# A change to a kernel

A Trainium2 kernel in raw Bass. Each change is traced through the code before it is run; then its result is given, and at the end why.

## The inputs

From the reference program:

~~~python
kernel_name = 'mk_early_fusion_d1_tok_img1024_r4_8daf4b'
~~~

The reference program's inputs, by name, type and shape:

~~~text
x: float32 [32, 3, 96, 96]
txt: float32 [32, 32, 256]
L0_tok_ln1_g: float32 [768]
L0_tok_ln1_b: float32 [768]
L0_tok_W_proj: float32 [768, 256]
L0_tok_b_proj: float32 [256]
L0_tok_ln2_g: float32 [256]
L0_tok_ln2_b: float32 [256]
L0_tok_cls_token: float32 [1, 1, 256]
L0_tok_pos_emb: float32 [1, 37, 256]
L0_attn_q_w: float32 [16, 64, 256]
L0_attn_q_b: float32 [16, 1, 64]
L0_attn_k_w: float32 [16, 64, 256]
L0_attn_k_b: float32 [16, 1, 64]
L0_attn_v_w: float32 [16, 64, 256]
L0_attn_v_b: float32 [16, 1, 64]
L0_attn_l_w: float32 [256, 1024]
L0_attn_l_b: float32 [1, 256]
L0_ffn_w_g: float32 [256, 8]
L0_ffn_c_fc: float32 [8, 256, 1024]
L0_ffn_c_proj: float32 [8, 1024, 256]
~~~

## The kernel

This version passes the check below. Parts that the changes do not touch are left out, as marked.

~~~python
from contextlib import ExitStack
import concourse.bass as bass
from concourse import mybir
F32 = mybir.dt.float32
F32R = mybir.dt.float32r
BF16 = mybir.dt.bfloat16
I32 = mybir.dt.int32
U32 = mybir.dt.uint32
ALU = mybir.AluOpType
ACT = mybir.ActivationFunctionType
AX = mybir.AxisListType.X
BATCH, SEQ, D = 32, 69, 256
NPATCH, NTXT, PD = 36, 32, 768
HEADS, HD = 16, 64
NEXP, FF, TOPK = 8, 1024, 2
TOKENS = BATCH * SEQ
CAP = TOPK * 5 * TOKENS // (4 * NEXP)
CAP += CAP % 2
EPS = 1e-5
SCALE = HD ** -0.5
KD = D // 128
# ... lines 22 to 29 stand in the diff
GROUPS = BATCH // BPG
GT = BPG * SEQ
TPG = 3
TR = GT // TPG
TILES = GROUPS * TPG
NQKV = 3 * PAIRS
UNITS = 2 * BPG
UH = HEADS // 2
UP = UH // 2
ROW = D + 1 + NEXP
NSLOT = NEXP * CAP
XR = CAP // 6
XT = CAP // XR
# ... lines 43 to 59 stand in the diff
    def of(self, f):
        if self.k is None:
            return f(self.i)
        return self.k * (f(self.i + self.span) - f(self.i)) + f(self.i)
def sweep(eng, body, n, head, tail, span):
    for i in range(head):
        body(Step(i))
    with eng.Fori(0, (n - head - tail) // span) as k:
        for i in range(head, head + span):
            body(Step(i, k, span))
    for i in range(n - tail, n):
        body(Step(i))
def wait(eng, sem, step, f):
    assert step.k is None or f(step.i) >= 0
    if step.k is not None or f(step.i) > 0:
        eng.wait_ge(sem, step.of(f))
def wait_apart(eng, sem, step, f):
    wait(eng, sem, step, f)
    if step.k is not None:
        eng.nop(nofuse=True)
def bank_uses():
    order = [("xt", 0, c) for c in range(KD)] + [("qkv", 0, c) for c in range(NQKV)]
    for g in range(GROUPS + 1):
# ... lines 83 to 85 left out
def qkv_of(u):
    first = (0, 0, 5, 8, 12, 15, 19, 22, NQKV)
    return range(first[u], first[u + 1])
def group_uses(g, u):
# ... lines 90 to 95 left out
    if g + 1 < GROUPS:
        if u == 0:
            uses += [("xt", g + 1, c) for c in range(KD)]
        uses += [("qkv", g + 1, c) for c in qkv_of(u)]
    return uses
# ... lines 101 to 107 stand in the diff
        def sb(name, shape, dt=F32, stack=ctx):
            return stack.enter_context(nc.sbuf_tensor(name, shape, dt))
        def sem(name):
            return ctx.enter_context(nc.semaphore(name))
        pair = [ctx.enter_context(nc.psum_tensor(f"pair{i}", [128, 2, 512], F32)) for i in range(2)]
        shared = [ctx.enter_context(nc.psum_tensor(f"shared{i}", [128, 512], F32)) for i in range(2)]
        vt_ps = ctx.enter_context(nc.psum_tensor("vt_ps", [128, 512], F32))
        ct_ps = ctx.enter_context(nc.psum_tensor("ct_ps", [128, 512], F32))
        ident = sb("ident", [128, 128])
        rows = sb("rows", [TR, TILES, ROW])
        xg = [sb(f"xg{i}", [XR, XT, ROW]) for i in range(2)]
        pos_sb = sb("pos_sb", [TR, TPG, D])
# ... lines 120 to 122 left out
        half = sb("half", [128, TPG])
# ... lines 124 to 127 left out
        bmem = ctx.enter_context(ExitStack())
        wq_hi = sb("wq_hi", [128, KD, NQKV * 128], F32R, bmem)
        wq_lo = sb("wq_lo", [128, KD, NQKV * 128], F32R, bmem)
        wl_hi = sb("wl_hi", [128, PAIRS, D], F32R, bmem)
        wl_lo = sb("wl_lo", [128, PAIRS, D], F32R, bmem)
        qkv = [sb(f"qkv{i}", [128, NQKV, GT], F32, bmem) for i in range(2)]
        ctx_hi = sb("ctx_hi", [128, PAIRS, GT], F32R, bmem)
        ctx_lo = sb("ctx_lo", [128, PAIRS, GT], F32R, bmem)
# ... lines 136 to 157 stand in the diff
        wl_raw = flat0[:, 0:PAIRS * D].rearrange("p (k n) -> p k n", k=PAIRS)
        at = PAIRS * D
        wp_raw = flat0[:, at:at + KP * D].rearrange("p (k n) -> p k n", k=KP)
        at += KP * D
        patch = [flat0[:, at + i * PD:at + (i + 1) * PD] for i in range(2)]
        at += 2 * PD
# ... lines 164 to 166 left out
        with ExitStack() as smem:
            xT_hi = sb("xT_hi", [128, KD, GT], F32R, smem)
            xT_lo = sb("xT_lo", [128, KD, GT], F32R, smem)
            expo = [sb(f"expo{i}", [SEQ, UH, SEQ], F32, smem) for i in range(2)]
            vals = [sb(f"vals{i}", [SEQ, UH, HD], F32, smem) for i in range(2)]
            top = sb("top", [SEQ, UH], F32, smem)
            zsum = sb("zsum", [SEQ, UH], F32, smem)
            zinv = sb("zinv", [SEQ, UH], F32, smem)
            yT = sb("yT", [128, KD, GT], F32, smem)
            x2T = sb("x2T", [128, KD, GT], F32, smem)
            xn = sb("xn", [TR, TPG, D], F32, smem)
            h2 = sb("h2", [TR, TPG, D], F32, smem)
            n_stat = sb("n_stat", [TR, TPG, 6], F32, smem)
            n_mv = sb("n_mv", [TR, TPG, 2], F32, smem)
            n_rs = sb("n_rs", [TR, TPG], F32, smem)
            m_stat = sb("m_stat", [TR, TPG, 6], F32, smem)
            m_mv = sb("m_mv", [TR, TPG, 2], F32, smem)
            m_rs = sb("m_rs", [TR, TPG], F32, smem)
        bmem.close()
        with ExitStack() as cmem:
# ... lines 187 to 190 left out
            first = sb("first", [TR, TOPK, TILES], F32, cmem)
# ... lines 192 to 214 left out
            yrow = [sb(f"yrow{i}", [XR, XT, D], F32, cmem) for i in range(2)]
        s_const, s_wp, s_small, s_wll = (sem(n) for n in ("s_const", "s_wp", "s_small", "s_wll"))
        s_wql = [sem(f"s_wql{i}") for i in range(2)]
        s_patch = [sem(f"s_patch{i}") for i in range(2)]
        s_pos, s_ident, s_wq_lo2, s_x2c = (sem(n) for n in ("s_pos", "s_ident", "s_wq_lo2", "s_x2c"))
# ... lines 220 to 227 stand in the diff
        s_z_ln, s_zmul = sem("s_z_ln"), sem("s_zmul")
        s_wq_hi, s_wq_lo, s_wl_hi, s_wl_lo = (sem(n) for n in ("s_wq_hi", "s_wq_lo", "s_wl_hi", "s_wl_lo"))
        s_full = [sem(f"s_full{i}") for i in range(2)]
        s_free = [sem(f"s_free{i}") for i in range(2)]
        s_h, s_n_ln, s_xn, s_xT_hi, s_xT_lo, s_qkv = (sem(n) for n in ("s_h", "s_n_ln", "s_xn", "s_xT_hi", "s_xT_lo", "s_qkv"))
        s_vt, s_score, s_top, s_sub, s_exp, s_zs, s_zi, s_val, s_ctx, s_c_hi, s_c_lo = (
            sem(n) for n in ("s_vt", "s_score", "s_top", "s_sub", "s_exp", "s_zs", "s_zi", "s_val", "s_ctx", "s_c_hi", "s_c_lo"))
        s_yT, s_h2, s_m_ln, s_x2, s_x2T, s_logit, s_h2_out = (
            sem(n) for n in ("s_yT", "s_h2", "s_m_ln", "s_x2", "s_x2T", "s_logit", "s_h2_out"))
        s_pool, s_masks, s_route, s_gap, s_egap, s_rank_ps, s_fill, s_sent = (
            sem(n) for n in ("s_pool", "s_masks", "s_route", "s_gap", "s_egap", "s_rank_ps", "s_fill", "s_sent"))
        s_fcl, s_pjl, s_fc_hi, s_fc_lo, s_pj_hi, s_pj_lo = (
            sem(n) for n in ("s_fcl", "s_pjl", "s_fc_hi", "s_fc_lo", "s_pj_hi", "s_pj_lo"))
        s_xg = [sem(f"s_xg{i}") for i in range(2)]
        s_xe, s_xe_hi, s_xe_lo, s_mid, s_gelu, s_act_hi, s_act_lo, s_y, s_yrow, s_added = (
            sem(n) for n in ("s_xe", "s_xe_hi", "s_xe_lo", "s_mid", "s_gelu", "s_act_hi", "s_act_lo", "s_y", "s_yrow", "s_added"))
        def use(kind, step, shift, c):
            bank = USE[(kind, step.i + shift, c)][0]
            return bank, lambda i: USE[(kind, i + shift, c)][1]
        def f32(ap):
            return ap.bitcast(F32)
        def piece(st):
            c = st.of(lambda i: (i - 2) * PIECE)
            return slice(c, c + PIECE) if st.k is None else bass.ds(c, PIECE)
        block = ctx.enter_context(nc.Block())
        @block.sync
        def _(sp):
            sp.dma_start(wp_raw, w_proj.rearrange("(k p) n -> p k n", p=128)).then_inc(s_wp, 16)
            sp.dma_start(patch[0], patches[0]).then_inc(s_patch[0], 16)
# ... lines 257 to 259 left out
            sp.dma_start(g2_sb[:, :], ln2_g.broadcast_to([128, D])).then_inc(s_small, 16)
            sp.dma_start(b2_sb[:, :], ln2_b.broadcast_to([128, D])).then_inc(s_small, 16)
            sp.dma_start(zb_sb[:, :], b_proj.broadcast_to([128, D])).then_inc(s_small, 16)
            sp.dma_start(patch[1], patches[1]).then_inc(s_patch[1], 16)
# ... lines 264 to 310 stand in the diff
                sp.dma_start(out_tile[:, bass.ds(g * TPG, TPG), :], h2[:, :, :]).then_inc(s_h2_out, 16)
            def load_fc(e):
                sp.dma_start(raw_fc[:, :, :], c_fc[e].rearrange("o (k p) n -> p (o k) n", p=128)).then_inc(s_fcl, 16)
            def load_pj(e):
                sp.dma_start(raw_pj[:, :, :], c_proj[e].rearrange("o (k p) n -> p (o k) n", p=128)).then_inc(s_pjl, 16)
            def load_slots(e, p):
                sp.dma_start(xg[p][:, :, :],
                             slots_dram[bass.ds(e * CAP, CAP), :].rearrange("(t p) n -> p t n", p=XR))\
                  .then_inc(s_xg[p], 16)
            bank, n = USE[("logit", GROUPS - 1, 0)]
            sp.wait_ge(s_full[bank], n)
            sp.wait_ge(s_c_lo, UNITS * GROUPS)
            sp.wait_ge(s_free[0], USE[("logit", GROUPS - 1, 0)][1] - 1)
            load_fc(slice(0, 1))
            load_pj(slice(0, 1))
            sp.wait_ge(s_sent, 16 * TOPK * TILES)
            load_slots(0, 0)
            def stage_d(st):
                if st.i + 1 < NEXP:
                    nxt = st.of(lambda i: i + 1)
                    if st.i >= 1:
                        wait_apart(sp, s_added, st, lambda i: 16 * XT * i)
                    load_slots(nxt, (st.i + 1) % 2)
                    wait_apart(sp, s_fc_lo, st, lambda i: 4 * (i + 1))
                    load_fc(bass.ds(nxt, 1))
                    wait_apart(sp, s_pj_lo, st, lambda i: 4 * (i + 1))
                    load_pj(bass.ds(nxt, 1))
            sweep(sp, stage_d, NEXP, 1, 1, 2)
            sp.wait_ge(s_h2_out, 16 * GROUPS)
            sp.wait_ge(s_added, 16 * XT * NEXP)
        @block.gpsimd
        def _(pool):
            pool.memset(half[:, :], -0.5).then_inc(s_half, 1)
            pool.memset(pos_sb[:, :, :], 0.0).then_inc(s_pool, 1)
# ... lines 345 to 355 left out
                      allow_small_or_imprecise_dtypes=True).then_inc(s_masks, 1)
            pool.iota(base[:, :, :], pattern=[[CAP, NEXP], [0, TOPK * TILES]], base=FAR, channel_multiplier=0,
                      allow_small_or_imprecise_dtypes=True).then_inc(s_masks, 1)
# ... lines 359 to 364 stand in the diff
                if st.i >= 2:
                    p = st.i % 2
                    wait(pool, s_zn, st, lambda i: i - 1)
                    pool.tensor_tensor(z_row[p][:, :], z_row[p][:, :], g2_sb[:, :], ALU.mult).then_inc(s_zmul, 1)
                    wait(pool, s_zmul, st, lambda i: i - 1)
                    pool.tensor_tensor(z_row[p][:, :], z_row[p][:, :], b2_sb[:, :], ALU.add).then_inc(s_zrow, 1)
                if 1 <= st.i <= PT:
                    root(z_rs[:, :], st, s_z_ln, lambda i: 3 * i, s_z_rs)
                if st.i in PIECES:
                    w = piece(st)
# ... lines 375 to 390 stand in the diff
                    pool.wait_ge(s_pool, 3)
                pool.dma_start(slots_dram[bass.ds(e * CAP, CAP), :].rearrange("(t p) n -> p t n", p=XR),
                               xg[1][:, :, :]).then_inc(s_fill, 16)
            def root_in(st, shift):
                root(n_rs[:, :], st, s_n_ln, lambda i: 3 * (i + shift + 1), s_n_rs)
            def root_mid(st, shift):
                root(m_rs[:, :], st, s_m_ln, lambda i: 3 * (i + shift + 1), s_m_rs)
                g = st.of(lambda i: i + shift)
                wait_apart(pool, s_x2, st, lambda i: i + shift + 1)
                dst = rows[:, g * TPG:(g + 1) * TPG, 0:D] if st.k is None else rows[:, bass.ds(g * TPG, TPG), 0:D]
                pool.tensor_copy(dst, xn[:, :, :]).then_inc(s_x2c, 1)
            def stage_b(st):
                if st.i + 1 < GROUPS:
                    root_in(st, 1)
                if st.i + 2 < GROUPS:
                    add_positions(st, 2)
# ... lines 407 to 416 stand in the diff
            pool.wait_ge(s_masks, 8)
            pool.wait_ge(s_fill, 16 * NEXP)
            pool.wait_ge(s_x2c, GROUPS)
            pool.wait_ge(s_route, ROUTED)
            for n in range(TOPK * TILES):
                pool.indirect_dma_start(slots_dram, bass.IndirectOffsetOnAxis(ap=slot_ix[:, n:n + 1].bitcast(U32), axis=0),
                                        rows[:, n % TILES, :], None, bounds_check=NSLOT - 1, oob_is_err=False)\
                    .then_inc(s_sent, 16)
            def stage_d(st):
                p = st.i % 2
                wait(pool, s_added, st, lambda i: 16 * XT * i)
                if st.i == 0:
                    pool.wait_ge(s_h2_out, 16 * GROUPS)
                for t in range(XT):
                    wait_apart(pool, s_yrow, st, lambda i: XT * i + t + 1)
                    pool.indirect_dma_start(out, bass.IndirectOffsetOnAxis(ap=xg[p][:, t, D:D + 1].bitcast(U32), axis=0),
                                            yrow[p][:, t, :], None, bounds_check=TOKENS - 1, oob_is_err=False,
                                            compute_op=ALU.add).then_inc(s_added, 16)
            sweep(pool, stage_d, NEXP, 1, 1, 2)
        @block.scalar
        def _(act):
            act.wait_ge(s_wp_s, KP)
            act.activation(wp_hi, wp_g[:, :, :], ACT.Copy).then_inc(s_wp_hi, 1)
            def stage_a(st):
                if st.i < PT:
                    p = st.i % 2
                    wait(act, s_pT, st, lambda i: i + 1)
                    wait(act, s_z, st, lambda i: i - 1)
                    for h in range(2):
                        act.activation(pT_hi[p][:, 3 * h:3 * h + 3, :],
                                       pair[p][:, h, 0:384].rearrange("p (k n) -> p k n", k=3), ACT.Copy)\
                            .then_inc(s_pT_hi, 1)
                if st.i in PIECES:
# ... lines 450 to 460 stand in the diff
                act.activation(qkv[(st.i + shift) % 2][:, c, :], shared[bank][:, 0:GT], ACT.Identity,
                               bias=bq_sb[:, c:c + 1]).then_inc(s_free[bank], 1)
            def put_xT(st, shift):
                for c in range(KD):
                    bank, nth = use("xt", st, shift, c)
                    wait(act, s_full[bank], st, nth)
                    act.activation(xT_hi[:, c, :], shared[bank][:, 0:GT], ACT.Copy).then_inc(s_xT_hi, 1)
# ... lines 468 to 472 left out
            def put_ctx(st, u):
                wait(act, s_ctx, st, lambda i: UNITS * i + u + 1)
                act.activation(ctx_hi[:, UP * (u % 2):UP * (u % 2 + 1), SEQ * (u // 2):SEQ * (u // 2 + 1)],
                               ct_ps[:, 0:UP * SEQ].rearrange("p (k n) -> p k n", k=UP), ACT.Copy)\
# ... lines 477 to 483 left out
            def put_x2T(st, shift):
                for c in range(KD):
                    bank, nth = use("x2t", st, shift, c)
                    wait(act, s_full[bank], st, nth)
                    act.activation(x2T[:, c, :], shared[bank][:, 0:GT], ACT.Copy).then_inc(s_free[bank], 1)
            act.wait_ge(s_const, 48)
            act.wait_ge(s_wl_lo, 2)
            put_xT(Step(0), 0)
            for c in range(NQKV):
                put_qkv(Step(0), 0, c)
            put_exp(Step(-1), UNITS - 1)
            def stage_b(st):
                more, before = st.i + 1 < GROUPS, st.i >= 1
# ... lines 497 to 518 left out
            def split_fc(st, shift, q):
# ... lines 520 to 522 left out
                act.activation(fc_hi[:, :, w], raw_fc[:, :, w], ACT.Copy).then_inc(s_fc_hi, 1)
            def split_pj(st, q):
                wait(act, s_pjl, st, lambda i: 16 * (i + 1))
                wait(act, s_y, st, lambda i: XT * i)
                w = slice(q * KF // 4, (q + 1) * KF // 4)
                act.activation(pj_hi[:, w, :], raw_pj[:, w, :], ACT.Copy).then_inc(s_pj_hi, 1)
# ... lines 529 to 551 left out
            sweep(act, stage_d, NEXP, 1, 1, 2)
        @block.vector
        def _(dve):
# ... lines 555 to 558 left out
            dve.tensor_copy(b1_wide, b1_sb[:, :].unsqueeze(2).broadcast_to([128, KP, 128])).then_inc(s_b1w, 1)
            dve.wait_ge(s_wp_hi, 1)
            dve.tensor_tensor(wp_lo, wp_g[:, :, :], f32(wp_hi), ALU.subtract).then_inc(s_wp_lo, 1)
            def norm_patches(st, shift):
                p = (st.i + shift) % 2
                wait(dve, s_patch[p], st, lambda i: 16 * ((i + shift) // 2 + 1))
                x = patch[p]
                for h in range(2):
                    stats = dve.bn_stats(a_stat[:, h, :], x[:, h * 384:(h + 1) * 384])
                stats.then_inc(s_a_ln, 1)
                wait_apart(dve, s_a_ln, st, lambda i: 3 * (i + shift) + 1)
                dve.bn_aggr(a_mv[:, :], a_stat[:, :, :].rearrange("p a b -> p (a b)")).then_inc(s_a_ln, 1)
                wait(dve, s_a_ln, st, lambda i: 3 * (i + shift) + 2)
                dve.tensor_scalar(a_rs[:, :], a_mv[:, 1:2], EPS, None, ALU.add).then_inc(s_a_ln, 1)
            def norm_patches_end(st, shift):
                p = (st.i + shift) % 2
                x = patch[p]
                wait(dve, s_a_rs, st, lambda i: i + shift + 1)
                dve.tensor_scalar(x, x, a_mv[:, 0:1], a_rs[:, 0:1], ALU.subtract, ALU.mult).then_inc(s_pn, 1)
            def low_patches(st):
                p = st.i % 2
                for h in range(2):
                    wait(dve, s_pT_hi, st, lambda i: 2 * i + h + 1)
                    dve.tensor_tensor(pT_lo[p][:, 3 * h:3 * h + 3, :],
                                      pair[p][:, h, 0:384].rearrange("p (k n) -> p k n", k=3),
                                      f32(pT_hi[p][:, 3 * h:3 * h + 3, :]), ALU.subtract).then_inc(s_pT_lo, 1)
            def norm_z(st):
# ... lines 586 to 592 stand in the diff
                wait_apart(dve, s_z_ln, st, lambda i: 3 * (i - 1) + 1)
                dve.bn_aggr(z_mv[:, :], z_stat[:, :]).then_inc(s_z_ln, 1)
                wait(dve, s_z_ln, st, lambda i: 3 * (i - 1) + 2)
                dve.tensor_scalar(z_rs[:, :], z_mv[:, 1:2], EPS, None, ALU.add).then_inc(s_z_ln, 1)
            def norm_z_end(st):
# ... lines 598 to 603 stand in the diff
            dve.tensor_tensor(zb_sb[:, :], zb_sb[:, :], vt_ps[:, 0:D], ALU.add).then_inc(s_zb, 1)
            dve.wait_ge(s_zb, 1)
            def stage_a(st):
                if st.i + 1 < PT:
# ... lines 608 to 610 left out
                if st.i < PT:
                    low_patches(st)
                if st.i + 1 < PT:
                    norm_patches_end(st, 1)
                if 1 <= st.i <= PT:
                    norm_z(st)
                if st.i in PIECES:
                    w = piece(st)
# ... lines 619 to 651 stand in the diff
                done.then_inc(s_xn, 1)
            def low_xT(st, shift):
                for c in range(KD):
                    bank, nth = use("xt", st, shift, c)
                    wait(dve, s_xT_hi, st, lambda i: KD * (i + shift) + c + 1)
                    dve.tensor_tensor(xT_lo[:, c, :], shared[bank][:, 0:GT], f32(xT_hi[:, c, :]), ALU.subtract)\
                        .then_inc(s_xT_lo, 1)
                    dve.wait_ge(s_xT_lo, st.of(lambda i: KD * (i + shift) + c + 1))
                    dve.sem_inc(s_free[bank], 1)
            def take_max(st, u):
                sc = pair[u % 2][0:SEQ, :, 0:UP * SEQ].rearrange("s e (q k) -> s e q k", k=SEQ)
# ... lines 663 to 668 left out
                dve.tensor_tensor(ex, sc, tp.unsqueeze(3).broadcast_to([SEQ, 2, UP, SEQ]), ALU.subtract)\
                    .then_inc(s_sub, 1)
            def weigh_values(st, u):
                wait(dve, s_exp, st, lambda i: UNITS * i + u + 1)
                dve.tensor_reduce(zsum[:, :], expo[u % 2][:, :, :], AX, ALU.add).then_inc(s_zs, 1)
# ... lines 674 to 678 left out
                zi = zinv[:, :].rearrange("s (e q) -> s q e", e=2).unsqueeze(3).broadcast_to([SEQ, UP, 2, HD])
                dve.tensor_tensor(vals[u % 2][:, :, :].rearrange("s (q e) d -> s q e d", e=2),
                                  vt_ps[0:SEQ, :].rearrange("s (q e d) -> s q e d", e=2, d=HD), zi, ALU.mult)\
                    .then_inc(s_val, 1)
            def low_ctx(st, u):
                at = (slice(None), slice(UP * (u % 2), UP * (u % 2 + 1)), slice(SEQ * (u // 2), SEQ * (u // 2 + 1)))
                wait(dve, s_c_hi, st, lambda i: UNITS * i + u + 1)
                dve.tensor_tensor(ctx_lo[at], ct_ps[:, 0:UP * SEQ].rearrange("p (k n) -> p k n", k=UP),
# ... lines 687 to 693 stand in the diff
                    wait(dve, s_full[bank], st, nth)
                    src = rows[:, g * TPG + a:g * TPG + b, 0:D] if st.k is None else rows[:, bass.ds(g * TPG + a, b - a), 0:D]
                    dve.tensor_tensor(h2[:, a:b, :], shared[bank][0:TR, 0:(b - a) * D].rearrange("p (t d) -> p t d", d=D),
                                      src, ALU.add).then_inc(s_free[bank], 1)
            def norm_mid(st, shift):
# ... lines 699 to 702 left out
                for t in range(TPG):
                    stats = dve.bn_stats(m_stat[:, t, :], h2[:, t, :])
                stats.then_inc(s_m_ln, 1)
                wait_apart(dve, s_m_ln, st, lambda i: 3 * (i + shift) + 1)
                for t in range(TPG):
                    stats = dve.bn_aggr(m_mv[:, t, :], m_stat[:, t, :])
                stats.then_inc(s_m_ln, 1)
                wait(dve, s_m_ln, st, lambda i: 3 * (i + shift) + 2)
                dve.tensor_scalar(m_rs[:, :], m_mv[:, :, 1], EPS, None, ALU.add).then_inc(s_m_ln, 1)
            def norm_mid_end(st, shift):
                wait(dve, s_m_rs, st, lambda i: i + shift + 1)
                for t in range(TPG):
                    done = dve.tensor_scalar(xn[:, t, :], h2[:, t, :], m_mv[:, t, 0:1], m_rs[:, t:t + 1],
                                             ALU.subtract, ALU.mult)
                done.then_inc(s_x2, 1)
# ... lines 718 to 728 stand in the diff
            def stage_b(st):
                more, before = st.i + 1 < GROUPS, st.i >= 1
                for u in range(UNITS):
                    if u == 0 and more:
                        norm_in(st, 1)
# ... lines 734 to 740 left out
                    elif more:
                        take_max(Step(st.i + 1, st.k, st.span), 0)
# ... lines 743 to 751 left out
            sweep(dve, stage_b, GROUPS, 1, 1, 2)
            last = Step(GROUPS)
# ... lines 754 to 762 left out
            bank, n = USE[("logit", GROUPS - 1, 0)]
# ... lines 764 to 767 left out
            src = logits[:, :, :]
            for k in range(TOPK):
# ... lines 770 to 775 left out
                if k == 0:
                    link(dve.scalar_tensor_tensor(rest[:, :, :], picked, -3.0e38, src, ALU.mult, ALU.add))
                    src = rest[:, :, :]
# ... lines 779 to 786 left out
            count = vt_ps[0:TR, 0:NEXP * TOPK * TILES]
            total = ct_ps[0:TR, 0:NEXP * TOPK * TILES]
            link(dve.tensor_tensor_scan(upto[:, :], restart[:, :, :].rearrange("p e j -> p (e j)"), total, 0.0,
                                        ALU.mult, ALU.add))
            link(dve.tensor_tensor(upto[:, :], upto[:, :], total, ALU.subtract))
            link(dve.tensor_tensor(rank[:, :], upto[:, :], count, ALU.add))
            every = "p e k t -> p (e k t)"
            link(dve.tensor_scalar(kept[:, :, :, :].rearrange(every), rank[:, :], float(CAP), None, ALU.is_lt))
            sl = slot[:, :, :].rearrange("p e j -> p (e j)")
            link(dve.tensor_tensor(rank[:, :], rank[:, :], base[:, :, :].rearrange("p e j -> p (e j)"), ALU.add))
            link(dve.scalar_tensor_tensor(sl, kept[:, :, :, :].rearrange(every), -float(FAR), rank[:, :], ALU.mult, ALU.add))
            link(dve.tensor_tensor(sl, sl, chosen[:, :, :, :].rearrange(every), ALU.mult))
            link(dve.tensor_reduce(slot_f[:, :], slot[:, :, :].rearrange("p e j -> p j e"), AX, ALU.add))
            link(dve.tensor_copy(slot_ix[:, :], slot_f[:, :]))
            link(dve.tensor_tensor(kept[:, :, :, :], kept[:, :, :, :], chosen[:, :, :, :], ALU.mult))
            for k in range(TOPK):
                link(dve.tensor_tensor(wgt[:, :, k, :], kept[:, :, k, :],
                                       prob[:, k, :].unsqueeze(1).broadcast_to([TR, NEXP, TILES]), ALU.mult))
            link(dve.tensor_tensor(rows[:, :, D + 1:], wgt[:, :, 0, :].rearrange("p e t -> p t e"),
                                   wgt[:, :, 1, :].rearrange("p e t -> p t e"), ALU.add))
            assert links[0] == ROUTED
            def low_fc(st, shift, q):
                wait(dve, s_fc_hi, st, lambda i: 4 * (i + shift) + q + 1)
                w = slice(q * FF // 4, (q + 1) * FF // 4)
                dve.tensor_tensor(fc_lo[:, :, w], raw_fc[:, :, w], f32(fc_hi[:, :, w]), ALU.subtract).then_inc(s_fc_lo, 1)
            def low_pj(st, q):
                wait(dve, s_pj_hi, st, lambda i: 4 * i + q + 1)
                w = slice(q * KF // 4, (q + 1) * KF // 4)
                dve.tensor_tensor(pj_lo[:, w, :], raw_pj[:, w, :], f32(pj_hi[:, w, :]), ALU.subtract).then_inc(s_pj_lo, 1)
            def low_xe(st, shift):
                for n in range(2 * KD):
                    c, h = n // 2, n % 2
                    w = slice(h * 3 * XR, (h + 1) * 3 * XR)
                    wait(dve, s_xe_hi, st, lambda i: 2 * KD * (i + shift) + n + 1)
                    dve.tensor_tensor(xe_lo[:, c, w], (vt_ps, ct_ps)[h][:, 0:3 * XR], f32(xe_hi[:, c, w]), ALU.subtract)\
                        .then_inc(s_xe_lo, 1)
            for q in range(4):
                low_fc(Step(0), 0, q)
            low_xe(Step(0), 0)
            def stage_d(st):
                p = st.i % 2
# ... lines 828 to 835 stand in the diff
                    wait(dve, s_gelu, st, lambda i: KF * i + f + 1)
                    if f == 0:
                        wait(dve, s_y, st, lambda i: XT * i)
                    dve.tensor_copy(act_hi[:, f, :], act_f[f % 2][:, :]).then_inc(s_act_hi, 1)
                    wait(dve, s_act_hi, st, lambda i: KF * i + f + 1)
                    dve.tensor_tensor(act_lo[:, f, :], act_f[f % 2][:, :], f32(act_hi[:, f, :]), ALU.subtract)\
# ... lines 842 to 845 left out
                for t in range(XT // 2):
                    if more:
                        low_fc(st, 1, t)
                    put_y(t)
                if more:
                    low_fc(st, 1, 3)
# ... lines 852 to 857 stand in the diff
            def three(dst, terms, n_max=None):
                last = len(terms) - 1
                for n, (l_hi, l_lo, r_hi, r_lo) in enumerate(terms):
                    pe.matmul(dst, l_hi, r_hi, start=(n == 0), stop=False)
# ... lines 862 to 868 left out
            def turn_patches(st, shift):
# ... lines 870 to 872 left out
                for k in range(KP):
                    done = pe.transpose(pair[p][:, k // 3, k % 3 * 128:(k % 3 + 1) * 128],
                                        patch[p][:, k * 128:(k + 1) * 128], ident[:, :])
                done.then_inc(s_pT, 1)
# ... lines 877 to 883 left out
            turn_patches(Step(0), 0)
            pe.wait_ge(s_wp_lo, 1)
            def stage_a(st):
                if st.i + 1 < PT:
# ... lines 888 to 894 stand in the diff
                return bank
            def taken(st, kind, shift, blocks):
                for bank in range(2):
                    mine = [c for c in blocks if USE[(kind, st.i + shift, c)][0] == bank]
                    if mine:
                        wait(pe, s_free[bank], st, lambda i: USE[(kind, i + shift, mine[-1])][1])
            def ready(st, kind, nxt, shift):
                if use(kind, st, shift, KD - 1)[0] != use(nxt, st, shift, 0)[0]:
                    taken(st, kind, shift, [KD - 1])
            def turn_x(st, shift):
                wait(pe, s_xn, st, lambda i: i + shift + 1)
                for c in range(KD):
                    bank = free(st, "xt", shift, c)
                    for t in range(TPG):
# ... lines 909 to 911 left out
            def project_qkv(st, shift, c):
# ... lines 913 to 915 left out
                w = slice(c * 128, (c + 1) * 128)
                three(shared[bank][:, 0:GT], [(wq_hi[:, k, w], wq_lo[:, k, w], xT_hi[:, k, :], xT_lo[:, k, :])
                                              for k in range(KD)]).then_inc(s_full[bank], 1)
            def turn_values(st, u):
# ... lines 920 to 923 left out
                for q, c in enumerate(blocks):
                    done = pe.transpose(vt_ps[0:SEQ, q * 128:(q + 1) * 128],
                                        qkv[st.i % 2][:, c, b * SEQ:(b + 1) * SEQ], ident[:, :])
                done.then_inc(s_vt, 1)
            def score(st, u):
                b, h = u // 2, u % 2
                s = slice(b * SEQ, (b + 1) * SEQ)
# ... lines 931 to 979 left out
            pe.wait_ge(s_z1, PT)
# ... lines 981 to 988 left out
            pe.wait_ge(s_wl_lo, 2)
            score(Step(0), 0)
            def stage_b(st):
# ... lines 992 to 1037 left out
            turn_slots(Step(0), 0)
            def stage_d(st):
                wait(pe, s_xe_lo, st, lambda i: 2 * KD * (i + 1))
                wait(pe, s_fc_lo, st, lambda i: 4 * (i + 1))
                for f in range(KF):
                    wait(pe, s_gelu, st, lambda i: KF * i + f - 1)
                    w = slice(f * 128, (f + 1) * 128)
# ... lines 1045 to 1049 left out
                for t in range(XT):
                    if t == XT // 2 and st.i + 1 < NEXP:
# ... lines 1052 to 1054 left out
                    wait(pe, s_yrow, st, lambda i: XT * i + t - 1)
                    r = slice(t * XR, (t + 1) * XR)
# ... lines 1057 to 1059 left out
            sweep(pe, stage_d, NEXP, 1, 1, 2)
def kernel(x, txt, L0_tok_ln1_g, L0_tok_ln1_b, L0_tok_W_proj, L0_tok_b_proj, L0_tok_ln2_g, L0_tok_ln2_b,
           L0_tok_cls_token, L0_tok_pos_emb, L0_attn_q_w, L0_attn_q_b, L0_attn_k_w, L0_attn_k_b,
           L0_attn_v_w, L0_attn_v_b, L0_attn_l_w, L0_attn_l_b, L0_ffn_w_g, L0_ffn_c_fc, L0_ffn_c_proj):
    import numpy as np
    import concourse.bacc as bacc
    from concourse.bass_utils import run_bass_kernel_spmd
    def blocks(w):
# ... lines 1068 to 1074 stand in the diff
    b_qkv = np.concatenate([np.stack([q, k], 1).reshape(2 * PAIRS, 128), v.reshape(PAIRS, 128)]).T
    inputs = dict(
        patches=p, txt=txt, ln1_g=np.asarray(L0_tok_ln1_g).reshape(KP, 128).T,
        ln1_b=np.asarray(L0_tok_ln1_b).reshape(KP, 128).T, w_proj=L0_tok_W_proj,
        b_proj=np.asarray(L0_tok_b_proj).reshape(1, D), ln2_g=np.asarray(L0_tok_ln2_g).reshape(1, D),
        ln2_b=np.asarray(L0_tok_ln2_b).reshape(1, D), cls=np.asarray(L0_tok_cls_token).reshape(1, D),
        pos=np.asarray(L0_tok_pos_emb).reshape(NPATCH + 1, D), w_qkv=w_qkv, b_qkv=b_qkv,
        w_l=np.asarray(L0_attn_l_w).T, b_l=np.asarray(L0_attn_l_b).reshape(KD, 128).T, w_g=L0_ffn_w_g,
# ... lines 1083 to 1085 left out
    for name, a in inputs.items():
        arrays[name] = np.ascontiguousarray(a)
        args[name] = nc.dram_tensor(name, arrays[name].shape, mybir.dt.from_np(arrays[name].dtype), kind="ExternalInput").ap()
    out = nc.dram_tensor("out", (TOKENS, D), F32, kind="ExternalOutput").ap()
    program(nc, **args, out=out)
    r = run_bass_kernel_spmd(nc, [arrays], core_ids=[0])
    return r.results[0]["out"].reshape(BATCH, SEQ, D)
~~~

## The check

Each version is built for the chip and then run in the instruction-level simulator with its race detector on. The run must end, and the outputs must be finite and agree with the reference within bounds. A version can fail by a data race, a semaphore race, a deadlock, NaN or inf, wrong values, a read of memory that it has not written, or a refusal by the build. The simulator fills memory that was never written with NaN and refuses most reads of bytes that still belong to an earlier tile. The race detector takes semaphore waits and drains, with what follows from them, as order. Queue order serves between TensorE's matmuls and transposes, except in the row-tile case below; on another engine it does not order a compute instruction's write after an earlier compute instruction's read, whatever the distance. It also counts as data races, when nothing orders them, two engines on one PSUM bank and 32-partition quadrant, reads included; two matmuls from different row tiles of one tiling mode into one bank and quadrant; and two Pool instructions in which different Q7 cores both read or both write the same 16 partitions, the cores being counted from each operand's start partition. A wait on an engine's compute instruction covers its earlier compute instructions. Most reads of SBUF or PSUM bytes last written under another tensor's name are refused, padding included.

## Change 1, to the kernel above

~~~diff
--- before.py
+++ after.py
@@ -22,8 +22,7 @@
 KP = PD // 128
 KF = FF // 128
 PAIRS = HEADS // 2
-NR = 4
-PT = NPATCH // NR
+PT = BATCH * NPATCH // 128
 PIECES = range(2, 8)
 PIECE = 3 * HEADS * HD // len(PIECES)
 BPG = 4
@@ -43,17 +42,19 @@
 HALVES = ((0, CAP // 2 + CAP // 2 % 2), (CAP // 2 + CAP // 2 % 2, CAP))
 ROUTED = 28
 FAR = 1 << 20
-def pos_runs():
-    runs = []
+def runs(first, count):
+    found = []
     for b in range(BPG):
         n = 0
-        while n <= NPATCH:
-            t, r = divmod(b * SEQ + n, TR)
-            m = min(NPATCH + 1 - n, TR - r)
-            runs.append((n, r, t, m))
+        while n < count:
+            t, r = divmod(b * SEQ + first + n, TR)
+            m = min(count - n, TR - r)
+            found.append((b, n, r, t, m))
             n += m
-    return runs
-POS_RUNS = pos_runs()
+    return found
+POS_RUNS = runs(0, 1 + NPATCH)
+PATCH_RUNS = runs(1, NPATCH)
+TEXT_RUNS = runs(1 + NPATCH, NTXT)
 class Step:
     def __init__(self, i, k=None, span=1):
         self.i, self.k, self.span = i, k, span
@@ -101,7 +102,7 @@
 def program(nc, patches, txt, ln1_g, ln1_b, w_proj, b_proj, ln2_g, ln2_b, cls, pos,
             w_qkv, b_qkv, w_l, b_l, w_g, c_fc, c_proj, ident_in, out):
     USE = bank_uses()
-    h_dram = nc.dram_tensor("h_rows", (TOKENS, D), F32, kind="Internal").ap()
+    z_dram = nc.dram_tensor("patch_rows", (PT * 128, D), F32, kind="Internal").ap()
     slots_dram = nc.dram_tensor("slot_rows", (NSLOT, ROW), F32, kind="Internal").ap()
     ctx = ExitStack()
     with ctx:
@@ -136,22 +137,22 @@
         bq_sb = sb("bq_sb", [128, NQKV], F32, bmem)
         bl_sb = sb("bl_sb", [128, KD], F32, bmem)
         wg_sb = sb("wg_sb", [128, KD, NEXP], F32, bmem)
+        z_stat = sb("z_stat", [128, 6], F32, bmem)
+        z_mv = sb("z_mv", [128, 2], F32, bmem)
+        z_rs = sb("z_rs", [128, 1], F32, bmem)
+        z_row = [sb(f"z_row{i}", [128, D], F32, bmem) for i in range(2)]
+        g2_sb = sb("g2_sb", [128, D], F32, bmem)
+        b2_sb = sb("b2_sb", [128, D], F32, bmem)
+        zb_sb = sb("zb_sb", [128, D], F32, bmem)
         with ExitStack() as amem:
             pT_hi = [sb(f"pT_hi{i}", [128, KP, 128], F32R, amem) for i in range(2)]
             pT_lo = [sb(f"pT_lo{i}", [128, KP, 128], F32R, amem) for i in range(2)]
             a_stat = sb("a_stat", [128, 2, 6], F32, amem)
             a_mv = sb("a_mv", [128, 2], F32, amem)
             a_rs = sb("a_rs", [128, 1], F32, amem)
-            z_stat = sb("z_stat", [128, 6], F32, amem)
-            z_mv = sb("z_mv", [128, 2], F32, amem)
-            z_rs = sb("z_rs", [128, 1], F32, amem)
-            z_row = [sb(f"z_row{i}", [128, D], F32, amem) for i in range(2)]
             wp_g = sb("wp_g", [128, KP, D], F32, amem)
             g1_sb = sb("g1_sb", [128, KP], F32, amem)
             b1_sb = sb("b1_sb", [128, KP], F32, amem)
-            g2_sb = sb("g2_sb", [128, D], F32, amem)
-            b2_sb = sb("b2_sb", [128, D], F32, amem)
-            zb_sb = sb("zb_sb", [128, D], F32, amem)
         flat0 = qkv[0][:, :, :].rearrange("p c n -> p (c n)")
         flat1 = qkv[1][:, :, :].rearrange("p c n -> p (c n)")
         wq_raw = flat1[:, 0:KD * NQKV * 128].rearrange("p (k n) -> p k n", k=KD)
@@ -220,8 +221,8 @@
         s_chosen = sem("s_chosen")
         s_a_rs, s_z_rs, s_n_rs, s_m_rs, s_half = (sem(n) for n in ("s_a_rs", "s_z_rs", "s_n_rs", "s_m_rs", "s_half"))
         s_rest_rows = sem("s_rest_rows")
-        s_zdma = [sem(f"s_zdma{i}") for i in range(2)]
-        s_rows = [sem("s_rows0"), sem("s_rows_rest")]
+        s_zdma = sem("s_zdma")
+        s_rows = [sem(f"s_rows{i}") for i in range(2)]
         s_a_ln, s_pn, s_pT, s_pT_hi, s_pT_lo, s_z, s_z1, s_zn, s_zrow, s_wp_s, s_wp_hi, s_wp_lo, s_b1w, s_bw, s_zb = (
             sem(n) for n in ("s_a_ln", "s_pn", "s_pT", "s_pT_hi", "s_pT_lo", "s_z", "s_z1", "s_zn", "s_zrow",
                              "s_wp_s", "s_wp_hi", "s_wp_lo", "s_b1w", "s_bw", "s_zb"))
@@ -264,47 +265,42 @@
             sp.dma_start(bq_sb[:, :], b_qkv).then_inc(s_const, 16)
             sp.dma_start(bl_sb[:, :], b_l).then_inc(s_const, 16)
             sp.dma_start(wg_sb[:, :, :], w_g.rearrange("(k p) n -> p k n", p=128)).then_inc(s_const, 16)
-            h_seq = h_dram.rearrange("(b s) d -> b s d", s=SEQ)
-            sp.dma_start(h_seq[:, 0, :], cls.broadcast_to([BATCH, D])).then_inc(s_rest_rows, 16)
-            sp.dma_start(h_seq[:, 1 + NPATCH:, :], txt).then_inc(s_rest_rows, 16)
+            every = rows[:, :, 0:D].rearrange("p (g t) d -> p t g d", t=TPG)
+            txt_seq = txt.rearrange("(g b) s d -> b s g d", b=BPG)
+            for b in range(BPG):
+                t, r = divmod(b * SEQ, TR)
+                sp.dma_start(every[r:r + 1, t, :, :], cls.unsqueeze(1).broadcast_to([1, GROUPS, D])).then_inc(s_rest_rows, 16)
+            for b, n, r, t, m in TEXT_RUNS:
+                sp.dma_start(every[r:r + m, t, :, :], txt_seq[b, n:n + m, :, :]).then_inc(s_rest_rows, 16)
+            sp.dma_start(wl_raw, w_l.rearrange("(k p) n -> p k n", p=128)).then_inc(s_wll, 16)
             sp.wait_ge(s_pool, 1)
-            for n, r, t, m in POS_RUNS:
+            for _, n, r, t, m in POS_RUNS:
                 sp.dma_start(pos_sb[r:r + m, t, :], pos[n:n + m, :]).then_inc(s_pos, 16)
-            h_slot = h_dram.rearrange("(b s) d -> s b d", s=SEQ)
-            def store_rows(st):
-                j = st.of(lambda i: i - 2)
-                p = st.i % 2
-                wait_apart(sp, s_zrow, st, lambda i: i - 1)
-                for r in range(NR):
-                    sp.dma_start(h_slot[bass.ds(j * NR + (1 + r), 1), :, :],
-                                 z_row[p][r * BATCH:(r + 1) * BATCH, :]).then_inc(s_zdma[p], 16)
+            def load_rows(st, shift):
+                g = st.of(lambda i: i + shift)
+                wait_apart(sp, s_zdma, st, lambda i: 16 * (i + shift + 2))
+                for b, n, r, t, m in PATCH_RUNS:
+                    sp.dma_start(rows[r:r + m, bass.ds(g * TPG + t, 1), 0:D],
+                                 z_dram[bass.ds((g * BPG + b) * NPATCH + n, m), :].rearrange("(m o) d -> m o d", o=1))\
+                      .then_inc(s_rows[(st.i + shift) % 2], 16)
             def stage_a(st):
                 if st.i in PIECES:
                     w = piece(st)
                     sp.dma_start(wq_raw[:, :, w], w_qkv.rearrange("(k p) n -> p k n", p=128)[:, :, w])\
                       .then_inc(s_wql[st.i % 2], 16)
-                if st.i == PT - 1:
-                    sp.dma_start(wl_raw, w_l.rearrange("(k p) n -> p k n", p=128)).then_inc(s_wll, 16)
-                if 1 <= st.i < PT:
-                    if st.i + 1 < PT:
-                        wait_apart(sp, s_pT, st, lambda i: i)
-                        j = st.of(lambda i: i + 1)
-                        sp.dma_start(patch[(st.i + 1) % 2],
-                                     patches[bass.ds(j, 1), :, :].rearrange("o p n -> (o p) n"))\
-                          .then_inc(s_patch[(st.i + 1) % 2], 16)
+                if st.i + 2 < PT:
+                    wait_apart(sp, s_pT, st, lambda i: i + 1)
+                    j = st.of(lambda i: i + 2)
+                    sp.dma_start(patch[st.i % 2], patches[bass.ds(j, 1), :, :].rearrange("o p n -> (o p) n"))\
+                      .then_inc(s_patch[st.i % 2], 16)
+                if st.i >= 4:
+                    load_rows(st, -4)
                 if st.i >= 2:
-                    store_rows(st)
-            sweep(sp, stage_a, PT + 2, 2, 3, 2)
-            for p in range(2):
-                sp.wait_ge(s_zdma[p], 16 * NR * ((PT + 1 - p) // 2))
-            sp.wait_ge(s_rest_rows, 32)
-            h_tile = h_dram.rearrange("(t p) d -> p t d", p=TR)
-            sp.dma_start(rows[:, 0:TPG, 0:D], h_tile[:, 0:TPG, :]).then_inc(s_rows[0], 16)
-            with sp.Fori(1, GROUPS) as g:
-                sp.dma_start(rows[:, bass.ds(g * TPG, TPG), 0:D],
-                             h_tile[:, bass.ds(g * TPG, TPG), :]).then_inc(s_rows[1], 16)
-                sp.wait_ge(s_rows[1], 16 * g)
-                sp.nop(nofuse=True)
+                    j = st.of(lambda i: i - 2)
+                    wait_apart(sp, s_zrow, st, lambda i: i - 1)
+                    sp.dma_start(z_dram[bass.ds(j * 128, 128), :], z_row[st.i % 2][:, :]).then_inc(s_zdma, 16)
+            sweep(sp, stage_a, PT + 2, 4, 4, 1)
+            load_rows(Step(PT + 2), -4)
             out_tile = out.rearrange("(t p) d -> p t d", p=TR)
             with sp.Fori(0, GROUPS) as g:
                 sp.wait_ge(s_h2, g + 1)
@@ -359,6 +355,11 @@
             def root(rs, st, ready, f, done):
                 wait(pool, ready, st, f)
                 pool.tensor_tensor(rs, rs, half[0:rs.shape[0], 0:rs.shape[1]], ALU.pow).then_inc(done, 1)
+            def add_positions(st, shift):
+                g = st.of(lambda i: i + shift)
+                wait(pool, s_rows[(st.i + shift) % 2], st, lambda i: 16 * len(PATCH_RUNS) * ((i + shift) // 2 + 1))
+                r = rows[:, g * TPG:(g + 1) * TPG, 0:D] if st.k is None else rows[:, bass.ds(g * TPG, TPG), 0:D]
+                pool.tensor_tensor(r, r, pos_sb[:, :, :], ALU.add).then_inc(s_h, 1)
             def stage_a(st):
                 if st.i + 1 < PT:
                     root(a_rs[:, :], st, s_a_ln, lambda i: 3 * (i + 2), s_a_rs)
@@ -375,16 +376,14 @@
                     wait(pool, s_wq_hi, st, lambda i: i - 1)
                     pool.tensor_tensor(wq_lo[:, 0, w], wq_raw[:, 0, w], f32(wq_hi[:, 0, w]), ALU.subtract)\
                         .then_inc(s_wq_lo, 1)
+                if st.i == PT - 1:
+                    pool.wait_ge(s_pos, 16 * len(POS_RUNS))
+                    pool.wait_ge(s_rest_rows, 16 * (BPG + len(TEXT_RUNS)))
+                    add_positions(Step(0), 0)
             pool.wait_ge(s_half, 1)
             root(a_rs[:, :], Step(0), s_a_ln, lambda i: 3, s_a_rs)
             pool.wait_ge(s_small, 80)
-            sweep(pool, stage_a, PT + 2, 2, 3, 2)
-            pool.wait_ge(s_pos, 16 * len(POS_RUNS))
-            def add_positions(st, shift):
-                g = st.of(lambda i: i + shift)
-                wait(pool, s_rows[st.i + shift > 0], st, lambda i: 16 * max(i + shift, 1))
-                r = rows[:, g * TPG:(g + 1) * TPG, 0:D] if st.k is None else rows[:, bass.ds(g * TPG, TPG), 0:D]
-                pool.tensor_tensor(r, r, pos_sb[:, :, :], ALU.add).then_inc(s_h, 1)
+            sweep(pool, stage_a, PT + 2, 3, 4, 2)
             def fill_slots(st):
                 e = st.of(lambda i: i)
                 if st.i == 0:
@@ -407,10 +406,9 @@
                 if st.i >= 1:
                     root_mid(st, -1)
                 fill_slots(st)
-            add_positions(Step(0), 0)
             root_in(Step(0), 0)
             add_positions(Step(0), 1)
-            sweep(pool, stage_b, GROUPS, 1, 2, 1)
+            sweep(pool, stage_b, GROUPS, 1, 3, 2)
             root_mid(Step(GROUPS), -1)
             pool.iota(rows[:, :, D:D + 1].bitcast(I32), pattern=[[TR, TILES], [0, 1]], base=0, channel_multiplier=1)\
                 .then_inc(s_masks, 1)
@@ -450,11 +448,11 @@
                     w = piece(st)
                     wait(act, s_wql[st.i % 2], st, lambda i: 16 * (i // 2))
                     act.activation(wq_hi[:, :, w], wq_raw[:, :, w], ACT.Copy).then_inc(s_wq_hi, 1)
-            sweep(act, stage_a, PT + 2, 2, 3, 2)
-            act.wait_ge(s_wll, 16)
-            for c in range(2):
-                w = slice(c * 4, (c + 1) * 4)
-                act.activation(wl_hi[:, w, :], wl_raw[:, w, :], ACT.Copy).then_inc(s_wl_hi, 1)
+                if st.i in (PT - 1, PT):
+                    act.wait_ge(s_wll, 16)
+                    w = slice((st.i - PT + 1) * 4, (st.i - PT + 2) * 4)
+                    act.activation(wl_hi[:, w, :], wl_raw[:, w, :], ACT.Copy).then_inc(s_wl_hi, 1)
+            sweep(act, stage_a, PT + 2, 3, 4, 2)
             def put_qkv(st, shift, c):
                 bank, nth = use("qkv", st, shift, c)
                 wait(act, s_full[bank], st, nth)
@@ -586,7 +584,7 @@
                 p = (st.i - 1) % 2
                 z = z_row[p][:, :]
                 wait(dve, s_z, st, lambda i: i)
-                wait(dve, s_zdma[p], st, lambda i: 16 * NR * ((i - 1) // 2))
+                wait(dve, s_zdma, st, lambda i: 16 * (i - 2))
                 dve.tensor_tensor(z, shared[p][:, 0:D], zb_sb[:, :], ALU.add).then_inc(s_z1, 1)
                 wait(dve, s_z1, st, lambda i: i)
                 dve.bn_stats(z_stat[:, :], z).then_inc(s_z_ln, 1)
@@ -598,6 +596,23 @@
                 z = z_row[st.i % 2][:, :]
                 wait(dve, s_z_rs, st, lambda i: i - 1)
                 dve.tensor_scalar(z, z, z_mv[:, 0:1], z_rs[:, 0:1], ALU.subtract, ALU.mult).then_inc(s_zn, 1)
+            def rows_of(st, shift):
+                g = st.of(lambda i: i + shift)
+                if st.k is None:
+                    return [rows[:, g * TPG + t, 0:D] for t in range(TPG)]
+                return [rows[:, bass.ds(g * TPG + t, 1), 0:D].rearrange("p o d -> p (o d)") for t in range(TPG)]
+            def norm_in(st, shift):
+                src = rows_of(st, shift)
+                wait(dve, s_h, st, lambda i: i + shift + 1)
+                for t in range(TPG):
+                    stats = dve.bn_stats(n_stat[:, t, :], src[t])
+                stats.then_inc(s_n_ln, 1)
+                wait_apart(dve, s_n_ln, st, lambda i: 3 * (i + shift) + 1)
+                for t in range(TPG):
+                    stats = dve.bn_aggr(n_mv[:, t, :], n_stat[:, t, :])
+                stats.then_inc(s_n_ln, 1)
+                wait(dve, s_n_ln, st, lambda i: 3 * (i + shift) + 2)
+                dve.tensor_scalar(n_rs[:, :], n_mv[:, :, 1], EPS, None, ALU.add).then_inc(s_n_ln, 1)
             norm_patches(Step(0), 0)
             norm_patches_end(Step(0), 0)
             dve.wait_ge(s_bw, 1)
@@ -619,33 +634,17 @@
                     wait(dve, s_wq_hi, st, lambda i: i - 1)
                     dve.tensor_tensor(wq_lo[:, 1, w], wq_raw[:, 1, w], f32(wq_hi[:, 1, w]), ALU.subtract)\
                         .then_inc(s_wq_lo2, 1)
-            sweep(dve, stage_a, PT + 2, 2, 3, 2)
-            for c in range(2):
-                dve.wait_ge(s_wl_hi, c + 1)
-                w = slice(c * 4, (c + 1) * 4)
-                dve.tensor_tensor(wl_lo[:, w, :], wl_raw[:, w, :], f32(wl_hi[:, w, :]), ALU.subtract)\
-                    .then_inc(s_wl_lo, 1)
-            def rows_of(st, shift):
-                g = st.of(lambda i: i + shift)
-                if st.k is None:
-                    return [rows[:, g * TPG + t, 0:D] for t in range(TPG)]
-                return [rows[:, bass.ds(g * TPG + t, 1), 0:D].rearrange("p o d -> p (o d)") for t in range(TPG)]
-            def norm_in(st, shift):
-                src = rows_of(st, shift)
-                wait(dve, s_h, st, lambda i: i + shift + 1)
-                for t in range(TPG):
-                    stats = dve.bn_stats(n_stat[:, t, :], src[t])
-                stats.then_inc(s_n_ln, 1)
-                wait_apart(dve, s_n_ln, st, lambda i: 3 * (i + shift) + 1)
-                for t in range(TPG):
-                    stats = dve.bn_aggr(n_mv[:, t, :], n_stat[:, t, :])
-                stats.then_inc(s_n_ln, 1)
-                wait(dve, s_n_ln, st, lambda i: 3 * (i + shift) + 2)
-                dve.tensor_scalar(n_rs[:, :], n_mv[:, :, 1], EPS, None, ALU.add).then_inc(s_n_ln, 1)
+                if st.i in (PT - 1, PT):
+                    dve.wait_ge(s_wl_hi, st.i - PT + 2)
+                    w = slice((st.i - PT + 1) * 4, (st.i - PT + 2) * 4)
+                    dve.tensor_tensor(wl_lo[:, w, :], wl_raw[:, w, :], f32(wl_hi[:, w, :]), ALU.subtract)\
+                        .then_inc(s_wl_lo, 1)
+                if st.i == PT:
+                    norm_in(Step(0), 0)
+            sweep(dve, stage_a, PT + 2, 3, 4, 2)
             def norm_in_end(st, shift):
                 src = rows_of(st, shift)
                 wait(dve, s_n_rs, st, lambda i: i + shift + 1)
-                wait(dve, s_x2c, st, lambda i: i + shift - 2)
                 for t in range(TPG):
                     done = dve.tensor_scalar(xn[:, t, :], src[t], n_mv[:, t, 0:1], n_rs[:, t:t + 1],
                                              ALU.subtract, ALU.mult)
@@ -687,7 +686,6 @@
                                   f32(ctx_hi[at]), ALU.subtract).then_inc(s_c_lo, 1)
             def residual(st, shift):
                 g = st.of(lambda i: i + shift)
-                wait(dve, s_h2_out, st, lambda i: 16 * (i + shift))
                 parts = ((0, 2), (2, TPG))
                 for n, (a, b) in enumerate(parts):
                     bank, nth = use("ytr", st, shift, n)
@@ -718,11 +716,12 @@
             def put_logits(st, shift):
                 g = st.of(lambda i: i + shift)
                 bank, nth = use("logit", st, shift, 0)
+                wait(dve, s_x2c, st, lambda i: i + shift + 1)
+                wait(dve, s_h2_out, st, lambda i: 16 * (i + shift + 1))
                 wait(dve, s_full[bank], st, nth)
                 dst = logits[:, g * TPG:(g + 1) * TPG, :] if st.k is None else logits[:, bass.ds(g * TPG, TPG), :]
                 dve.tensor_copy(dst, shared[bank][0:TR, 0:TPG * NEXP].rearrange("p (t e) -> p t e", e=NEXP))\
                     .then_inc(s_free[bank], 1)
-            norm_in(Step(0), 0)
             norm_in_end(Step(0), 0)
             low_xT(Step(0), 0)
             take_max(Step(0), 0)
@@ -828,8 +827,6 @@
                 col = D + 1 + st.of(lambda i: i)
                 def put_y(t):
                     wait(dve, s_y, st, lambda i: XT * i + t + 1)
-                    if t == 0:
-                        wait(dve, s_added, st, lambda i: 16 * XT * (i - 1))
                     w = xg[p][:, t, col:col + 1] if st.k is None else xg[p][:, t, bass.ds(col, 1)]
                     dve.tensor_scalar(yrow[p][:, t, :], shared[t % 2][0:XR, 0:D], w, None, ALU.mult).then_inc(s_yrow, 1)
                 for f in range(KF):
@@ -852,6 +849,9 @@
                     low_xe(st, 1)
                 for t in range(XT // 2, XT):
                     put_y(t)
+                wait(dve, s_added, st, lambda i: 16 * XT * i)
+                if st.k is not None:
+                    dve.nop(nofuse=True)
             sweep(dve, stage_d, NEXP, 1, 1, 2)
         @block.tensor
         def _(pe):
@@ -888,7 +888,7 @@
                     turn_patches(st, 1)
                 if st.i < PT:
                     project(st)
-            sweep(pe, stage_a, PT + 2, 2, 3, 2)
+            sweep(pe, stage_a, PT + 2, 3, 4, 2)
             def free(st, kind, shift, c):
                 bank, nth = use(kind, st, shift, c)
                 wait(pe, s_free[bank], st, lambda i: nth(i) - 1)
@@ -1068,7 +1068,7 @@
         return np.asarray(w).reshape(PAIRS, 128, -1)
     side = 96 // 16
     p = np.asarray(x).reshape(BATCH, 3, side, 16, side, 16).transpose(0, 2, 4, 3, 5, 1)
-    p = p.reshape(BATCH, PT, NR, PD).transpose(1, 2, 0, 3).reshape(PT, NR * BATCH, PD)
+    p = p.reshape(PT, 128, PD)
     q, k, v = blocks(L0_attn_q_w), blocks(L0_attn_k_w), blocks(L0_attn_v_w)
     w_qkv = np.concatenate([np.stack([q, k], 1).reshape(2 * PAIRS, 128, D), v]).transpose(2, 0, 1).reshape(D, NQKV * 128)
     q, k, v = blocks(L0_attn_q_b), blocks(L0_attn_k_b), blocks(L0_attn_v_b)
~~~

### Trace

1. Hunks in order.
 - PT becomes 32*36//128 = 9, the same number as before; NR goes.
 - `runs` yields POS_RUNS, PATCH_RUNS and TEXT_RUNS.
 - `h_dram` becomes `z_dram`, 1152 rows.
 - `z_stat`, `z_mv`, `z_rs`, `z_row`, `g2_sb`, `b2_sb`, `zb_sb` move from `amem` to `bmem`.
 - `s_zdma` becomes one semaphore; `s_rows` becomes two by parity.
 - SP: cls and text load straight into `rows`, `wl_raw` loads early, `load_rows` is new, patch prefetch goes two ahead, and the sweep becomes `4, 4, 1`.
 - Pool: `add_positions` moves; sweeps become `3, 4, 2` and `1, 3, 2`.
 - ACT and DVE: the wl split moves into `stage_a`; `norm_in(Step(0), 0)` moves up; sweeps `3, 4, 2`.
 - DVE: waits on `s_x2c` and `s_h2_out` move to `put_logits`; the `s_added` wait moves to the end of `stage_d`.
 - PE sweep `3, 4, 2`; host patch layout is now sequence-major.

2. Host layout and `z_dram`. `p.reshape(PT, 128, PD)` puts patch row b*36+n at flat row, and the store writes `z_dram[j*128 : j*128+128]`. `load_rows` reads row `(g*BPG+b)*NPATCH + n`. The flat orders match. PATCH_RUNS for b=0 starts at s=1 (r=1, t=0, m=36); b=1 starts at 70, giving 22 rows in t=0 and 14 in t=1. The mapping is sound.

3. Are enough stores complete before a load? Group g needs rows below 144(g+1). Group 0 needs 144 rows, two stores, and the wait is 16*2 = 32. Group 7 needs 1152 rows, nine stores, and the wait is 16*9 = 144. That closes by full completion counts.

4. Sweep counts. With n = 11, `3, 4, 2` gives two trips over stages 3,4 and 5,6, with tail 7..10. The Pool's `1, 3, 2` over 8 groups gives two trips over 1,2 and 3,4, tail 5,6,7. These keep parity, because span 2 leaves `st.i % 2` equal to the true parity.

5. SP's `sweep(sp, stage_a, PT + 2, 4, 4, 1)` runs `eng.Fori(0, (11-4-4)//1)`, three trips, each with the one body `Step(4, k, 1)`. The true stages are 4, 5, 6, and `st.of` gives them. But Python selectors use `st.i`, which is 4 on every trip. Does any selector in `stage_a` depend on parity? Four do:
 - `.then_inc(s_wql[st.i % 2], 16)`
 - `patch[st.i % 2]` with `s_patch[st.i % 2]`
 - `s_rows[(st.i + shift) % 2]`
 - `z_row[st.i % 2]`
 All pick index 0 on true stage 5, where the consumers, with span 2, use index 1.

6. Follow `s_wql`. True stages 2, 4, 5, 6 raise `s_wql[0]`; stages 3 and 7 raise `s_wql[1]`. ACT at stage 4 waits `s_wql[0] >= 16 * (4 // 2)` = 32, meant for pieces 2 and 4. Piece 5 also adds to `s_wql[0]`, and SP issues it as the first line of trip 5. What has SP observed by then? In trip 4 it waited for `s_pT >= 5`, `s_zdma >= 32` and `s_zrow >= 3`. The third z row follows DVE's stage-4 `norm_z_end`, hence DVE's stage 3, hence `s_wq_hi >= 2`, which means ACT finished piece 3. Nothing there shows that ACT has passed its wait for piece 4. So pieces 4 and 5 can both be in flight on one semaphore, and the wait for 32 can be met by a mixture. The Trainium skill's DMA page says that two DMAs in flight sharing one semaphore can let a wait pass before the earlier has fully landed. This suspicion stands.

7. Follow `patch`. Stage 4 loads patch tile 6 into `patch[0]`; stage 5 waits `s_pT >= 6`, meaning tiles 0..5 were transposed, and loads tile 7 also into `patch[0]`. Nothing on SP has waited for tile 6 to land or be turned. DVE's `norm_patches` reads tile 6 from `patch[0]` after `s_patch[0] >= 64`, so the tile-7 write is unordered with that read, and with the tile-6 write. The Trainium skill's DMA page states that same-queue DMAs are not ordered in completion. This is a data race, a few lines after step 6 in SP's program.

8. Does the run end otherwise? ACT at stage 5 waits `s_wql[1] >= 32`. That semaphore has 16 from stage 3, and its next 16 come at SP stage 7. SP stage 6 waits `s_zrow >= 5`, which needs DVE's stage-6 `norm_z_end`, after DVE's stage 5 `wait(dve, s_wq_hi, st, lambda i: i - 1)` for 4, which needs ACT's piece 5. That is a cycle: a hang on every schedule, if nothing stops the run sooner. `s_patch[1]` would also end at 48 against a wait of 64 for tile 7.

9. `s_zdma` in the head. Store 0 (stage 2) and store 1 (stage 3) share it, and SP issues store 1 after `s_zrow >= 2` with no wait on store 0. DVE's norm_z at stage 3 waits for `s_zdma >= 16`. Store 1 needs only the second z row, from `norm_z_end` at DVE stage 3. Its call lies in left-out lines; but norm_z at stage 3 rewrites `z_mv`, which that end still reads, so the end must come earlier. Store 1 can thus add to the semaphore while DVE still waits for store 0. This is a second wait that different increments can meet, one trip earlier than step 6.

10. Remaining hunks. `put_logits` waits `s_x2c >= g+1` and `s_h2_out` 16*(g+1) before the next `norm_in_end` and residual; the removed waits are covered if that order holds, with the call order left out. `stage_d`'s final `s_added` wait covers the earlier removed one. Moving small buffers to `bmem` is a few KiB, and the total cannot be formed from the printed lines.

11. Weighing. The one-span sweep misroutes stage 5. Increments shared between in-flight DMAs come first in program order (`s_zdma` at stage 3, `s_wql[0]` at stage 5), then the overwrite of `patch[0]`, then the hang, which needs the run to go on past these. The forecast is a semaphore race, with a data race or a hang as alternatives should the detector see the shared counters differently.

Verdict before the run: it fails with a semaphore race (chance of passing: 4 in 100).

### Result

The version failed with a semaphore race.

~~~text
SemaphoreRace: SP (I-93) increments semaphore 119:s_zdma from 16 to 32 and is not ordered after DVE (I-1940)'s wait for it >= 16, which can be met by SP (I-88) (incremented it to 16) and also by this update: on hardware the wait may pass after either.
~~~

## Trying a fix

Step 9 found it: DVE's stage-3 wait for `s_zdma` 16 can count store 1 (16 to 32). Waiting for store 0 first repairs this. `s_rows` lacks the same order between groups; step 5's one-span SP sweep needs true parity.

~~~diff
--- before.py
+++ after.py
@@ -280,4 +280,5 @@
                 g = st.of(lambda i: i + shift)
                 wait_apart(sp, s_zdma, st, lambda i: 16 * (i + shift + 2))
+                wait_apart(sp, s_rows[(st.i + shift) % 2], st, lambda i: 16 * len(PATCH_RUNS) * ((i + shift) // 2))
                 for b, n, r, t, m in PATCH_RUNS:
                     sp.dma_start(rows[r:r + m, bass.ds(g * TPG + t, 1), 0:D],
@@ -298,7 +299,9 @@
                 if st.i >= 2:
                     j = st.of(lambda i: i - 2)
+                    wait(sp, s_zdma, st, lambda i: 16 * (i - 2))
                     wait_apart(sp, s_zrow, st, lambda i: i - 1)
                     sp.dma_start(z_dram[bass.ds(j * 128, 128), :], z_row[st.i % 2][:, :]).then_inc(s_zdma, 16)
-            sweep(sp, stage_a, PT + 2, 4, 4, 1)
+            for i in range(PT + 2):
+                stage_a(Step(i))
             load_rows(Step(PT + 2), -4)
             out_tile = out.rearrange("(t p) d -> p t d", p=TR)
~~~

Each store now follows the increments of all earlier stores, and each group's loads follow those of the group two before on the same `s_rows` semaphore. Unrolling SP's eleven stages gives stage 5 its true parity, closing the patch overwrite and the hang of steps 6 to 8. The new waits depend only on DMAs already issued, so they close no cycle. The remaining risk is call order in left-out DVE lines, for `xn` and `h2`. Chance of passing: 80 in 100.

The patched version passed the check.

The run confirms that the three edits together pass; it tested none alone, and the patched version was not run on a chip. The patch cures the reported fault: store 1 now follows store 0's increments. From stage 4 on, the added store wait repeats the one in `load_rows`. Given up are the overlap of stores 0 and 1, that of a group's loads with those of the group two before, and SP's loop. Counting by parity, as before the change, would also serve `s_zdma`, if `load_rows` then waits on both semaphores.

## Why change 1 failed

For a wait for at least a count, an increment that the wait did not count, and that is large enough to stand in for one that it counted, is safe only when it is ordered after that wait or after the increments that the wait counted.

Before the change, `s_zdma[p]` kept the two buffers' stores apart.

A run on a chip could go wrong. The Trainium skill's DMA page says that two in-flight DMAs on one semaphore can let a wait pass before the earlier has landed, so `z_row[0]` could be overwritten while its store still reads it (not run).

The trace in hindsight. The forecast was right, and step 9 decided it. Its call order rested on left-out lines, inferred soundly from `z_mv`. Its "one trip earlier than step 6" is loose: stage 3 lies in SP's straight-line head, two stages before the stage 5 of step 6.

The result settles step 9 only. Steps 6, 7 and 8 recount correctly from the code, but no run reported what they found. All of it comes from `sweep(sp, stage_a, PT + 2, 4, 4, 1)`, and the patched version lacks it, as it unrolls SP's stages. Step 10 left the `put_logits` call order open.

The trace passed over one more shared counter. `load_rows` for group 2, at SP stage 6, raises `s_rows[0]` while Pool's wait for group 0 stands only at its stage 8, and SP does not wait for group 0's loads. The patched version adds that wait on `s_rows`.

To carry over. Where several DMAs raise one semaphore, as after a change that merges per-buffer semaphores into one, check at every wait whether a DMA on it that the wait does not count can be issued before that wait passes and before the DMAs it counts have completed; if so, its increments can stand in for the earlier DMA's.
